# Two-layer graph network with normalised residual updates and edge messages

A Trainium2 kernel in raw Bass, and a series of changes to it. Each change is traced through the code, then its result is given.

The 6250 nodes are held as 49 blocks of 128, handled in seven units of seven blocks, and the edges are handled in groups of 1024, four groups to a body. In each layer the vector and scalar engines normalise `x_sb` into `h_sb` and split it into three bf16 terms in `parts`, so that one-hot matmuls in `gather` and `extra` can fetch source rows beside the indirect DMAs of the gpsimd queue. Each group's weighted rows or GELU messages are then multiplied by one-hot windows of destinations and summed into `sums_sb`. Between the layers, `residual`, `centre`, `normed` and `table_rows` update `x_sb` and `h_sb` unit by unit, in a pipeline over the tensor, scalar and vector engines. Order between engines comes from hand-written semaphores, such as `s_x[u]`, `s_tabc`, `s_parts[layer]` and `s_picked[layer]`, and the waits on them.

## The inputs

The reference program's inputs, by name, type and shape:

~~~text
x: float32 [6250, 64]
src: int32 [200000]
dst: int32 [200000]
edge_attr_64: float32 [200000, 64]
edge_weight: float32 [200000]
L0_gnn_W: float32 [64, 64]
L0_gnn_b: float32 [64]
L1_gnn_W_msg: float32 [128, 64]
L1_gnn_b_msg: float32 [64]
L1_gnn_W_upd: float32 [64, 64]
L1_gnn_b_upd: float32 [64]
L1_gnn_eps: float32 [1]
~~~

## The kernel

This version passes the check below. Parts that the changes do not touch are left out, as marked.

~~~python
import concourse.bass as bass
from concourse import mybir
from contextlib import ExitStack
def two_layer_gnn(
    nc: bass.Bass,
    x: bass.AP,
    src: bass.AP,
    dst: bass.AP,
    edge_attr: bass.AP,
    edge_weight: bass.AP,
    W0: bass.AP,
    b0: bass.AP,
    W_msg: bass.AP,
    b_msg: bass.AP,
    W_upd: bass.AP,
    b_upd: bass.AP,
    eps: bass.AP,
    out: bass.AP,
):
    fp32 = mybir.dt.float32
    i32 = mybir.dt.int32
    u16 = mybir.dt.uint16
# ... lines 23 to 25 left out
    ALU = mybir.AluOpType
    ACT = mybir.ActivationFunctionType
    AX = mybir.AxisListType
    N, D = x.shape
    E = src.shape[0]
    P = 128
    NB = -(-N // P)
    FULL = N // P
    TAIL = N - FULL * P
    KB = 7
    UNITS = NB // KB
    assert UNITS * KB == NB and FULL == NB - 1 and TAIL > 0
    KD = KB * D
    FIRST = UNITS // 2 + 1
    J = 8
    G = P * J
    SLOTS = 4
    NG = -(-E // G)
    NG = -(-NG // SLOTS) * SLOTS
    BODIES = NG // SLOTS
    LAST = NG - 1
    assert (NG - 1) * G < E <= NG * G
    TWICE = NG * G - E
    assert TWICE % J == 0
    WIN = 72
    MAXW = -(-N // WIN)
    DA = D + 1
    HALF = (P, NG - P)
    ROWS2 = (HALF[1] - 1) // 16 * 16
    LN_EPS = 1e-5
    DEG_EPS = 1e-6
    JG = J - 1
    EXTRA = ((1, 1), (1, 1))
    YS = 2
    TWOS = BODIES // 2
    assert BODIES % 2 == 1 and not EXTRA[0][YS // 2] == 0
    JP = [[JG - (s % 2 == 1 and EXTRA[layer][s // 2]) for s in range(SLOTS)] for layer in range(2)]
    JPY = [JP[0], [JP[0][s] - (s == YS) for s in range(SLOTS)]]
    GATHERED = [TWOS * (JPY[0][s] + JPY[1][s]) + JPY[0][s] for s in range(SLOTS)]
    SPLIT = 3
    PAIRS = NG // 2
    PE2 = 2 * P
    PE3 = 3 * P
    h0_table = nc.dram_tensor("h0_table", (N, D), fp32, kind="Internal").ap()
    p1_table = nc.dram_tensor("p1_table", (N, D), fp32, kind="Internal").ap()
    last_src = nc.dram_tensor("last_src", (2, KB, NG, P), i16, kind="Internal").ap()
    QB = (KB + 1) // 2
    BANK = 512
    assert QB * P == BANK and KB * DA <= BANK
    CONSTS = 7
    ctx = ExitStack()
    with ctx:
        def sb(name, shape, dt=fp32):
            return ctx.enter_context(nc.sbuf_tensor(name, shape, dt))
        def sem(name):
            return ctx.enter_context(nc.semaphore(name))
# ... lines 82 to 100 left out
        def prep(flat, n):
            return flat[:, n * 2 * G:(n + 1) * 2 * G].rearrange("p (h e) -> p h e", h=2)
# ... lines 103 to 147 left out
        ps = ctx.enter_context(nc.psum_tensor("ps", [P, 8, 512], fp32))
# ... lines 149 to 237 left out
        def width(layer, i):
            return PE3 if EXTRA[layer][i] else PE2
        def extras(layer, b, i):
            return b * sum(EXTRA[layer]) + sum(EXTRA[layer][0:i + 1])
        def unit(t, u):
            return t[:, u * KB:(u + 1) * KB, :]
        def nodes(u):
            return sums_sb[0:D, u * KB * P:(u + 1) * KB * P].rearrange("f (n p) -> f n p", p=P)
        def block_nodes(n):
            return sums_sb[:, n * P:(n + 1) * P]
        @block.sync
        def _(sp):
# ... lines 250 to 254 left out
            def blocks(table, lo, hi):
                return table[lo * P:hi * P, :].rearrange("(n p) d -> p n d", p=P)
            def load_edges(to, a, loaded):
                sp.dma_start(to[:, 0, :], a[0:P * G].rearrange("(r e) -> r e", e=G)).then_inc(loaded, 16)
                sp.dma_start(to[0:ROWS2, 1, :],
                             a[P * G:(P + ROWS2) * G].rearrange("(r e) -> r e", e=G)).then_inc(loaded, 16)
                sp.dma_start(to[ROWS2:HALF[1] - 1, 1, :],
                             a[(P + ROWS2) * G:LAST * G].rearrange("(r e) -> r e", e=G)).then_inc(loaded, 16)
                sp.dma_start(to[HALF[1] - 1:HALF[1], 1, :],
                             a[E - G:E].rearrange("(r e) -> r e", e=G)).then_inc(loaded, 16)
            def load_x(u):
                if u < UNITS - 1:
                    sp.dma_start(unit(x_sb, u), blocks(x, u * KB, (u + 1) * KB)).then_inc(s_x[u], 16)
                else:
                    sp.dma_start(x_sb[:, u * KB:FULL, :], blocks(x, u * KB, FULL)).then_inc(s_x[u], 16)
                    sp.dma_start(x_sb[0:TAIL, FULL, :], x[FULL * P:N, :]).then_inc(s_x[u], 16)
            for u in range(UNITS - 1):
                load_x(u)
            sp.wait_ge(s_pad, 1)
            load_x(UNITS - 1)
            load_edges(src_raw, src, s_src)
            load_edges(dst_raw, dst, s_dst)
            load_edges(w_raw, edge_weight, s_wt)
            def store(table, u, done):
                if u < UNITS - 1:
                    sp.dma_start(blocks(table, u * KB, (u + 1) * KB), unit(h_sb, u)).then_inc(done, 16)
                else:
                    sp.dma_start(blocks(table, u * KB, FULL), h_sb[:, u * KB:FULL, :]).then_inc(done, 16)
                    sp.dma_start(table[FULL * P:N, :], h_sb[0:TAIL, FULL, :]).then_inc(done, 16)
            def load_bc(layer, q, i):
                v = last_src[1].rearrange("k g e -> k (g e)")[:, bass.ds(q * PE2, PE2)].rearrange(
                    "(a k) n -> a k n", a=1)
                sp.dma_start(src_bc[:, i, :, 0:PE2], v.to_broadcast([P, KB, PE2])).then_inc(s_bc[layer][i], 16)
                if EXTRA[layer][i]:
                    v = last_src[0].rearrange("k g e -> k (g e)")[:, bass.ds(q * PE2 + P, P)].rearrange(
                        "(a k) n -> a k n", a=1)
                    sp.dma_start(src_bc[:, i, :, PE2:PE3], v.to_broadcast([P, KB, P])).then_inc(s_bc[layer][i], 16)
# ... lines 292 to 314 left out
            def load_ea(g, s):
                at = E - G if isinstance(g, int) and g == LAST else g * G
                v = edge_attr[bass.ds(at, G), :].rearrange("(p j) d -> p (j d)", j=J)
                sp.dma_start(ea[:, s, :], v).then_inc(s_ea[s], 16)
            for s in range(SLOTS):
                load_ea(s, s)
            def next_bc(layer, b, s):
                sp.wait_ge(s_pick[layer], 2 * b + (s // 2 + 2))
                load_bc(layer, 2 * b + (s // 2 + 3), (s // 2 + 1) % 2)
            def load_y(c):
                v = last_src[0].rearrange("k g e -> k (g e)")[:, bass.ds((c * (2 * SLOTS) + (SLOTS + YS)) * P, P)]
                sp.dma_start(src_y[:, :, 0:P], v.rearrange("(a k) n -> a k n", a=1).to_broadcast([P, KB, P])
                             ).then_inc(s_bcy, 16)
            sp.wait_ge(s_pick[0], 1)
            load_bc(0, 2, 0)
            sp.wait_ge(s_tabw[0], (UNITS + 1) * 16)
            sp.wait_ge(s_parts[0], UNITS)
            load_y(0)
            with sp.Fori(0, TWOS - 1) as c:
                for s in (0, 2):
                    next_bc(0, c * 2, s)
                next_bc(0, c * 2 + 1, 0)
                sp.wait_ge(s_ypick, c + 1)
                load_y(c + 1)
                next_bc(0, c * 2 + 1, 2)
            for s in (0, 2):
                next_bc(0, BODIES - 3, s)
            next_bc(0, BODIES - 2, 0)
            sp.wait_ge(s_pick[0], PAIRS)
            for i in range(2):
                load_bc(1, i, i)
            sp.wait_ge(s_pad, 2)
            for u in range(UNITS):
                load_x(u)
            sp.wait_ge(s_pick[1], 1)
            load_bc(1, 2, 0)
            for u in range(UNITS):
                sp.wait_ge(s_tabc, u + 1)
                store(p1_table, u, s_tabw[1])
            with sp.Fori(0, BODIES - 2) as b:
                for s in range(SLOTS):
                    sp.wait_ge(s_et, b * SLOTS + (s + 1))
                    load_ea((b + 1) * SLOTS + s, s)
                    if s % 2 == 0:
                        next_bc(1, b, s)
            for s in range(SLOTS):
                sp.wait_ge(s_et, (BODIES - 2) * SLOTS + s + 1)
                load_ea((BODIES - 1) * SLOTS + s, s)
                if s == 0:
# ... lines 364 to 369 left out
        def _(pool):
# ... lines 371 to 385 left out
            for layer, table in ((0, h0_table), (1, p1_table)):
                if layer == 1:
                    pool.wait_ge(s_agg, UNITS)
                    nc.gpsimd.memset(sums_sb[D:DA, :], 0.0).then_inc(s_cleared, 1)
                pool.wait_ge(s_tabw[layer], (UNITS + 1) * 16)
                def gathers(turn, tiles):
                    for s in range(SLOTS):
                        pool.wait_ge(s_const, CONSTS)
                        pool.wait_ge(s_idx[s], turn)
                        pool.wait_ge(s_used[s], turn)
                        if s == 0:
                            pool.sem_inc(s_passed, 1)
                        for j in range(tiles[s]):
                            nc.gpsimd.indirect_dma_start(
                                out=rows[:, s, j, 0:D], out_offset=None, in_=table[:, :],
                                in_offset=bass.IndirectOffsetOnAxis(ap=idx[:, s, j:j + 1].bitcast(u32), axis=0),
                            ).then_inc(s_gat[s], 16)
                if layer == 0:
                    with pool.Fori(0, TWOS) as c:
                        for odd in range(2):
                            gathers(pool.snap(c * 2 + (odd + 1)), JPY[odd])
# ... lines 407 to 412 left out
        def _(act):
            def copy_dw(layer, g, slot):
                if layer == 0:
                    nc.scalar.copy(dw[:, slot, 1, :].unsqueeze(2), w_tab[:, :, bass.ds(g, 1)])
                nc.scalar.copy(dw[:, slot, 0, :].unsqueeze(2), dst_tab[:, :, bass.ds(g, 1)]).then_inc(s_dw[layer], 1)
            def copy_idx(g, s):
                nc.scalar.copy(idx[:, s, :].unsqueeze(2), src_tab[:, :, bass.ds(g, 1)]).then_inc(s_idx[s], 1)
            def square(layer, u):
                act.wait_ge(s_sub[layer], u + 1)
                if u >= 2:
                    act.wait_ge(s_var[layer], u - 1)
                nc.scalar.activation(sq[:, u % 2, :, :], unit(h_sb, u), ACT.Square).then_inc(s_sq[layer], 1)
            def root(layer, u):
                at = slice(u * KB, (u + 1) * KB)
                act.wait_ge(s_var[layer], u + 1)
                nc.scalar.activation(ln_m[:, 2, at], ln_m[:, 1, at], ACT.Sqrt, bias=ln_eps[:, 0:1],
                                     scale=1.0 / D).then_inc(s_std[layer], 1)
            def high(layer, u):
                nc.scalar.copy(unit(parts, u)[:, :, 0:D], unit(h_sb, u)).then_inc(s_hi[layer], 1)
            def middle(layer, u):
                act.wait_ge(s_rest[layer], u + 1)
                nc.scalar.copy(unit(parts, u)[:, :, D:2 * D], sq[:, u % 2, :, :]).then_inc(s_mid[layer], 1)
            def take(first, to, done):
                for half in range(2):
                    r = HALF[half]
                    act.wait_ge(s_tr, first + half + 1)
                    for m in range(2):
                        last = nc.scalar.copy(
                            to[:, 4 * m:4 * m + 4, half * P:half * P + r],
                            psR[half][:, m, :].rearrange("p (j g) -> p j g", g=P)[:, :, 0:r])
                    last.then_inc(done, 1)
            for u in range(UNITS + 1):
                if u < UNITS:
                    square(0, u)
                if u:
                    root(0, u - 1)
            take(0, src_tab, s_srct)
            act.wait_ge(s_srct, 2)
            for s in range(SLOTS):
                copy_idx(s, s)
            for half in range(2):
                r = HALF[half]
                v = src_f[0:r, half, :].rearrange("r (p j) -> r j p", j=J)[:, JG - 1:J, :]
                for k in range(KB):
                    last = nc.scalar.activation(src_last[0:r, half, :, k, :], v, ACT.Copy, bias=-float(k * P))
            last.then_inc(s_last, 1)
            act.wait_ge(s_h[0], UNITS)
            for u in range(UNITS):
                high(0, u)
            take(2, dst_tab, s_dwt)
            for u in range(UNITS):
                middle(0, u)
            take(4, w_tab, s_dwt)
            act.wait_ge(s_tables, 1)
# ... lines 467 to 469 left out
            def hot(layer, b, s):
                act.wait_ge(s_dw[layer], b * SLOTS + (s + 1))
                act.wait_ge(s_done, b * SLOTS + (layer * NG + s + 1))
                for j in range(J):
                    last = nc.scalar.activation(hots[s][:, j, :], iota[:, :], ACT.Abs, scale=-1.0,
                                                bias=dw[:, s, 0, j:j + 1])
                last.then_inc(s_dist[layer], 1)
                act.wait_ge(s_dist[layer], b * SLOTS + (s + 1))
                nc.scalar.activation(hots[s], hots[s], ACT.Relu, scale=-1.0,
                                     bias=1.0).then_inc(s_oh[layer], 1)
            act.wait_ge(s_zero, 1)
            act.wait_ge(s_tabw[0], (UNITS + 1) * 16)
            act.wait_ge(s_parts[0], UNITS)
            def first(c, odd, last_body):
                b = c * 2 + odd
                for s in range(SLOTS):
                    g = b * SLOTS + s
                    hot(0, b, s)
                    act.wait_ge(s_gat[s], c * (16 * (JPY[0][s] + JPY[1][s])) + 16 * (JPY[0][s] + odd * JPY[1][s]))
                    if last_body:
                        copy_idx(s, s)
                    else:
                        copy_idx((b + 1) * SLOTS + s, s)
                    act.wait_ge(s_dw[0], g + 1)
                    act.wait_ge(s_prow[0], g + 2)
                    if s % 2 and EXTRA[0][s // 2]:
                        act.wait_ge(s_xrow[0], extras(0, b, s // 2))
                    if odd and s == YS:
                        act.wait_ge(s_yrow, c + 2)
                    for j in range(J):
                        last = nc.scalar.activation(wrows[s][:, j, :], rows[:, s, j, :], ACT.Copy,
                                                    scale=dw[:, s, 1, j:j + 1])
                    last.then_inc(s_used[s], 1)
                    act.wait_ge(s_done, g + 3)
                    if last_body and s >= 2:
                        copy_dw(1, s - 2, s - 2)
                    else:
                        copy_dw(0, g + 2, (s + 2) % SLOTS)
            with act.Fori(0, TWOS) as c:
                for odd in range(2):
                    first(c, odd, False)
            first(TWOS, 0, True)
            act.wait_ge(s_scale, 1)
            for u in range(UNITS + 3):
                if u >= 3:
                    v = u - 3
                    act.wait_ge(s_ht, v + 1)
                    if v >= 2:
                        act.wait_ge(s_tab, v - 1)
                    nc.scalar.copy(hT[:, v % 2, 0:QB - 1, :], psH[v % 2][:, 0:QB - 1, :])
                    nc.scalar.copy(hT[0:D, v % 2, QB - 1, :], psH[v % 2][0:D, QB - 1, :]).then_inc(s_htc, 1)
                if u < UNITS:
                    square(1, u)
                if 1 <= u <= UNITS:
                    root(1, u - 1)
                if u >= 3:
                    act.wait_ge(s_htc, v + 1)
                    nc.scalar.activation(nodes(v)[:, 0:KB:2, :], hT[0:D, v % 2, :, :], ACT.Copy,
                                         scale=scale1[0:D, 0:1])
                    nc.scalar.activation(nodes(v)[:, 1:KB:2, :], hT[D:P, v % 2, 0:QB - 1, :], ACT.Copy,
                                         scale=scale1[D:P, 0:1]).then_inc(s_seed, 1)
            act.wait_ge(s_picked[0], NG)
            for u in range(UNITS):
                act.wait_ge(s_tabc, u + 1)
                high(1, u)
                if u:
                    middle(1, u - 1)
            middle(1, UNITS - 1)
            def message(b, s):
                act.wait_ge(s_et, b * SLOTS + (s + 1))
                nc.scalar.copy(eT[:, :], psT[:, :]).then_inc(s_etc, 1)
                hot(1, b, s)
                act.wait_ge(s_used[s], b + (1 + BODIES + 1))
                nc.scalar.activation(msgs[s], pre[:, s % 2, :], ACT.Gelu_apprx_tanh).then_inc(s_msg, 1)
            act.wait_ge(s_tabw[1], (UNITS + 1) * 16)
            act.wait_ge(s_parts[1], UNITS)
            with act.Fori(0, BODIES - 1) as b:
                for s in range(SLOTS):
                    message(b, s)
                    act.wait_ge(s_done, b * SLOTS + (NG + s + 3))
                    copy_dw(1, b * SLOTS + (s + 2), (s + 2) % SLOTS)
                    copy_idx((b + 1) * SLOTS + s, s)
            for s in range(SLOTS):
# ... lines 553 to 560 left out
        def _(pe):
            pe.wait_ge(s_const, CONSTS)
            def turn(a, half, to):
                r = HALF[half]
                v = a[0:r, half, :].rearrange("r (p j) -> r j p", j=J)
                for j in range(J):
                    last = nc.tensor.transpose(to[:, j // 4, (j % 4) * P:(j % 4) * P + r],
                                               v[:, j, :], ident[0:r, 0:r])
                last.then_inc(s_tr, 1)
# ... lines 570 to 584 left out
            pe.wait_ge(s_rowf, 1)
            nc.tensor.matmul(psS[:, 0:NG], ones_row[:, :], row_f[:, 0, :],
                             start=True, stop=True).then_inc(s_base_ps, 1)
            pe.wait_ge(s_wt, 64)
            for half in range(2):
                pe.wait_ge(s_dwt, half + 1)
                turn(w_raw, half, psR[half])
            def gather(layer, b, s, shift):
                g = b * SLOTS + (s + shift)
                pair = 2 * b + (s + shift) // 2
                at = (s + shift) % 2 * P
                pe.wait_ge(s_pick[layer], pair + 1)
                if shift:
                    pe.wait_ge(s_prow[layer], g)
                for n in range(NB):
                    last = nc.tensor.matmul(psG[(s + shift) % 2], pick[layer][(s + shift) // 2 % 2][:, n, at:at + P],
                                            parts[:, n, :], start=(n == 0), stop=(n == NB - 1))
                last.then_inc(s_picked[layer], 1)
            def extra(layer, i, half):
                for n in range(half * NB // 2, (half + 1) * NB // 2):
                    last = nc.tensor.matmul(psX, pick[layer][i][:, n, PE2:PE3], parts[:, n, :],
                                            start=(n == 0), stop=(n == NB - 1))
                return last
            def next_gathers(layer, b, s):
                i = (s + 1) // 2 % 2
                if s % 2:
                    gather(layer, b, s, 1)
                    if EXTRA[layer][i]:
                        pe.wait_ge(s_xrow[layer], extras(layer, b + (s + 1) // SLOTS, i) - 1)
                        extra(layer, i, 0)
                else:
                    if EXTRA[layer][i]:
                        extra(layer, i, 1).then_inc(s_xpicked[layer], 1)
                    gather(layer, b, s, 1)
            def gather_y(c):
                pe.wait_ge(s_ypick, c + 1)
                pe.wait_ge(s_yrow, c + 1)
                for n in range(NB):
                    last = nc.tensor.matmul(psY, pick_y[:, n, :], parts[:, n, :], start=(n == 0), stop=(n == NB - 1))
                last.then_inc(s_ypicked, 1)
            def product(layer, s, lhs, width, sets, done):
                for j in range(J):
                    at = j % sets * width
                    last = nc.tensor.matmul(psW[s % 2][at:at + width, :], lhs(j), hots[s][:, j, :],
                                            start=(j < sets), stop=(j >= J - sets))
                last.then_inc(done[layer], 1)
            def window(layer, b, s, lhs, width, sets):
                pe.wait_ge(s_oh[layer], b * SLOTS + (s + 1))
                pe.wait_ge(s_acc[layer], b * SLOTS + (s + 1))
                product(layer, s, lhs, width, sets, s_win)
            def more_flags(b):
                return pe.value_load(row_i[0:1, bass.ds(b * SLOTS, 1), 3], min_val=0, max_val=2 ** SLOTS - 1)
            def more_windows(layer, b, s, lhs, width, sets, more):
                g = b * SLOTS + s
                with pe.If((more & (1 << s)) > 0):
                    count = pe.value_load(row_i[0:1, bass.ds(g, 1), 1], min_val=1, max_val=MAXW)
                    before = pe.value_load(row_i[0:1, bass.ds(g, 1), 2], min_val=0, max_val=MAXW * NG)
                    with pe.Fori(0, count - 1) as i:
                        pe.wait_ge(s_more_oh[layer], before + i + 1)
                        product(layer, s, lhs, width, sets, s_more_win)
            idle = ident[:, :].bitcast(bf16)
            def busy(n):
                for _ in range(n):
                    nc.tensor.matmul(psG[0], idle[:, 0:P], idle[:, 0:SPLIT * D], start=True, stop=True)
            pe.wait_ge(s_parts[0], UNITS)
            pe.wait_ge(s_dwt, 4)
            gather(0, 0, 0, 0)
            if EXTRA[0][0]:
                extra(0, 0, 0)
            pe.wait_ge(s_tables, 1)
            def first(c, odd, last_body):
                b = c * 2 + odd
                for s in range(SLOTS):
                    if not (last_body and s == SLOTS - 1):
                        next_gathers(0, b, s)
                    if odd and s == YS - 2:
                        gather_y(c)
                    if s == 0:
                        more = more_flags(b)
                    if last_body and s == SLOTS - 1:
                        pe.wait_ge(s_prow[0], NG)
                        busy(28)
                    if s % 2:
                        for r in (s - 1, s):
                            pe.wait_ge(s_used[r], b + 2)
                            window(0, b, r, lambda j, r=r: wrows[r][:, j, :], DA, 1)
                        for r in (s - 1, s):
                            more_windows(0, b, r, lambda j, r=r: wrows[r][:, j, :], DA, 1, more)
            with nc.Fori(0, TWOS, engines=(mybir.EngineType.PE,), hint_back_edge=True) as c:
                for odd in range(2):
                    first(c, odd, False)
            first(TWOS, 0, True)
            pe.wait_ge(s_done, NG + SLOTS)
            pe.wait_ge(s_acc[0], NG + 2)
            pe.wait_ge(s_w, 16 * 11)
            def sums_product(u, rows_of, W, width, to):
                for k in range(KB):
                    last = nc.tensor.matmul(to[:, k * width:(k + 1) * width], block_nodes(u * KB + k)[0:rows_of, :], W,
                                            start=True, stop=True)
                return last
            for u in range(UNITS + 4):
                if u < UNITS:
                    if u >= 2:
                        pe.wait_ge(s_x1, u - 1)
                    sums_product(u, DA, W0_sb[:, :], DA, psU[u % 2]).then_inc(s_agg, 1)
                busy(16)
                if 3 <= u < UNITS + 3:
                    v = u - 3
                    pe.wait_ge(s_h[1], v + 1)
                    if v >= 2:
                        pe.wait_ge(s_htc, v - 1)
                    for q in range(QB):
                        w = min(2, KB - 2 * q) * D
                        last = nc.tensor.transpose(psH[v % 2][0:w, q, :],
                                                   unit(h_sb, v)[:, 2 * q:min(2 * q + 2, KB), :].rearrange(
                                                       "p n d -> p (n d)"), ident[:, :])
                    last.then_inc(s_ht, 1)
                if u >= 4:
                    v = u - 4
                    pe.wait_ge(s_htc, v + 1)
                    if v >= 2:
                        pe.wait_ge(s_tabc, v - 1)
                    for q in range(QB):
                        w = min(2, KB - 2 * q) * D
                        last = nc.tensor.matmul(psP[v % 2][:, q * P:q * P + w], hT[0:w, v % 2, q, :],
                                                W1a_sb[0:w, 0:w], start=True, stop=True)
                    last.then_inc(s_tab, 1)
            def edge_transpose(b, s, shift):
                slot = (s + shift) % SLOTS
                g = b * SLOTS + (s + shift)
                pe.wait_ge(s_ea[slot], (b + (s + shift) // SLOTS + 1) * 16)
                if shift:
                    pe.wait_ge(s_etc, g)
                for q in range(J // 2):
                    last = nc.tensor.transpose(psT[:, q * P:(q + 1) * P], ea[:, slot, q * P:(q + 1) * P],
                                               ident[:, :])
                last.then_inc(s_et, 1)
            def edge_product(b, s, shift):
                g = b * SLOTS + (s + shift)
                pe.wait_ge(s_etc, g + 1)
                if shift:
                    pe.wait_ge(s_used[s], b + (1 + BODIES + 1))
                for q in range(J // 2):
                    last = nc.tensor.matmul(psM[:, q * P:(q + 1) * P], eT[:, q * P:(q + 1) * P],
                                            W1b_sb[:, :], start=True, stop=True)
                last.then_inc(s_em, 1)
            pe.wait_ge(s_tabc, UNITS)
            edge_transpose(0, 0, 0)
            pe.wait_ge(s_parts[1], UNITS)
            gather(1, 0, 0, 0)
            if EXTRA[1][0]:
                extra(1, 0, 0)
            edge_product(0, 0, 0)
            def second(b, last_body):
                for s in range(SLOTS):
                    if not (last_body and s == SLOTS - 1):
                        edge_transpose(b, s, 1)
                        if last_body and s == 1:
                            gather(1, b, s, 1)
                        elif not (last_body and s == 2):
                            next_gathers(1, b, s)
                    last_group = last_body and s == SLOTS - 1
                    if last_group:
                        pe.wait_ge(s_prow[1], NG)
                        busy(28)
                    if s % 2:
                        pe.wait_ge(s_msg, b * SLOTS + (s + 1 + 2))
                        for r in (s - 1, s):
                            window(1, b, r, lambda j, r=r: msgs[r][:, j * D:(j + 1) * D], D, 2)
                    if not last_group:
                        edge_product(b, s, 1)
                    if s == 0:
# ... lines 757 to 765 left out
            for u in range(UNITS):
                if u >= 2:
                    pe.wait_ge(s_fin_b, u - 1)
                sums_product(u, P, Wu_sb[:, :], D, psN[u % 2]).then_inc(s_fin_mm, 1)
                busy(5)
        @block.vector
        def _(dve):
            at = [0, 0]
            def meta(ins):
                at[0] += 1
                ins.then_inc(s_dvm, 1)
                dve.wait_ge(s_dvm, at[0])
            def step(ins):
                at[1] += 1
                ins.then_inc(s_ln, 1)
                dve.wait_ge(s_ln, at[1])
# ... lines 782 to 788 left out
            def m(q, u):
                return ln_m[:, q, u * KB:(u + 1) * KB]
            def mb(q, u):
                return m(q, u).unsqueeze(2).to_broadcast([P, KB, D])
            def centre(layer, u):
                step(nc.vector.tensor_reduce(m(0, u), unit(x_sb, u), AX.X, ALU.add))
                nc.vector.scalar_tensor_tensor(out=unit(h_sb, u), in0=mb(0, u), scalar=-1.0 / D,
                                               in1=unit(x_sb, u), op0=ALU.mult,
                                               op1=ALU.add).then_inc(s_sub[layer], 1)
            def variance(layer, u):
                dve.wait_ge(s_sq[layer], u + 1)
                nc.vector.tensor_reduce(m(1, u), sq[:, u % 2, :, :], AX.X, ALU.add).then_inc(s_var[layer], 1)
            def normed(layer, u):
                dve.wait_ge(s_std[layer], u + 1)
                step(nc.vector.reciprocal(m(3, u), m(2, u)))
                nc.vector.scalar_tensor_tensor(out=unit(h_sb, u), in0=unit(h_sb, u), scalar=0.0,
                                               in1=mb(3, u), op0=ALU.max, op1=ALU.mult).then_inc(s_h[layer], 1)
            def rest(layer, u):
                dve.wait_ge(s_hi[layer], u + 1)
                if u >= 2:
                    dve.wait_ge(s_parts[layer], u - 1)
                nc.vector.tensor_tensor(sq[:, u % 2, :, :], unit(h_sb, u), unit(parts, u)[:, :, 0:D],
                                        ALU.subtract).then_inc(s_rest[layer], 1)
            def low(layer, u):
                dve.wait_ge(s_mid[layer], u + 1)
                nc.vector.tensor_tensor(unit(parts, u)[:, :, 2 * D:3 * D], sq[:, u % 2, :, :],
                                        unit(parts, u)[:, :, D:2 * D], ALU.subtract).then_inc(s_parts[layer], 1)
            for u in range(UNITS + 2):
                if u < UNITS:
# ... lines 818 to 865 left out
            def onehots(layer, slot, done):
                nc.vector.tensor_tensor(hots[slot], iota[:, :].unsqueeze(1).to_broadcast([P, J, WIN]),
                                        dw[:, slot, 0, :].unsqueeze(2).to_broadcast([P, J, WIN]),
                                        ALU.is_equal).then_inc(done, 1)
            def sources(layer, i, turn):
                dve.wait_ge(s_bc[layer][i], turn * (32 if width(layer, i) == PE3 else 16))
            def pick_half(layer, i, half):
                w = width(layer, i)
                for c in range(0, FIRST) if half == 0 else range(FIRST, UNITS):
                    last = nc.vector.tensor_scalar(pick[layer][i][:, c * KB:(c + 1) * KB, :], src_bc[:, i, :, 0:w],
                                                   node_f[:, c:c + 1], None, ALU.is_equal)
                if half == 1:
                    last.then_inc(s_pick[layer], 1)
                return last
            def next_pick(layer, b, s):
                if s % 2:
                    dve.wait_ge(s_picked[layer], b * SLOTS + (s + 1))
                    dve.wait_ge(s_pick[layer], 2 * b + (s + 3) // 2)
                    sources(layer, (s + 3) // 2 % 2, b + ((s + 3) // 4 + 1))
                    pick_half(layer, (s + 3) // 2 % 2, 0)
                else:
                    pick_half(layer, (s // 2 + 1) % 2, 1)
            def second_pick(layer):
                dve.wait_ge(s_pick[layer], 1)
                sources(layer, 1, 1)
                pick_half(layer, 1, 0)
            def picked_rows(layer, b, s, shift):
                slot = (s + shift) % SLOTS
                dve.wait_ge(s_picked[layer], b * SLOTS + (s + shift + 1))
                nc.vector.tensor_reduce(rows[:, slot, JG, 0:D], psG[slot % 2].rearrange("p (q d) -> p d q", q=SPLIT),
                                        AX.X, ALU.add).then_inc(s_prow[layer], 1)
            def extra_rows(layer, b, s):
                dve.wait_ge(s_xpicked[layer], extras(layer, b, s // 2))
                nc.vector.tensor_reduce(rows[:, s + 1, JG - 1, 0:D], psX.rearrange("p (q d) -> p d q", q=SPLIT),
                                        AX.X, ALU.add).then_inc(s_xrow[layer], 1)
            def pick_y_part(c, lo, hi):
                if lo == 0:
                    dve.wait_ge(s_bcy, c * 16 + 16)
                for k in range(lo, hi):
                    last = nc.vector.tensor_scalar(pick_y[:, k * KB:(k + 1) * KB, :], src_y[:, :, 0:P],
                                                   node_f[:, k:k + 1], None, ALU.is_equal)
                if hi == UNITS:
                    last.then_inc(s_ypick, 1)
            def y_rows(c):
                dve.wait_ge(s_ypicked, c + 1)
                nc.vector.tensor_reduce(rows[:, YS, JG - 1, 0:D], psY.rearrange("p (q d) -> p d q", q=SPLIT),
                                        AX.X, ALU.add).then_inc(s_yrow, 1)
            def more_flags(b):
                return dve.value_load(row_i[0:1, bass.ds(b * SLOTS, 1), 3], min_val=0, max_val=2 ** SLOTS - 1)
            def base_of(b, s):
                return dve.value_load(row_i[0:1, bass.ds(b * SLOTS + s, 1), 0], min_val=0, max_val=N - 1)
# ... lines 917 to 941 left out
            for u in range(UNITS):
                low(0, u)
                if u + 2 < UNITS:
                    rest(0, u + 2)
            dve.wait_ge(s_tr, 6)
            sources(0, 0, 1)
# ... lines 948 to 951 left out
            picked_rows(0, 0, 0, 0)
            def first(c, odd, last_body):
                b = c * 2 + odd
                for s in range(SLOTS):
                    if not last_body or s == 0:
                        next_pick(0, b, s)
                    if s == 0:
                        more = more_flags(b)
                    if last_body and s == 0:
                        nc.vector.memset(x_sb[:, FULL, :], 0.0).then_inc(s_pad, 1)
                    if s % 2 == 0:
                        base0 = base_of(b, s)
                    else:
                        base1 = base_of(b, s)
                    if last_body and s == 2:
                        pick_half(1, 0, 1)
                    if not (last_body and s == SLOTS - 1):
                        if s % 2 == 0 and EXTRA[0][s // 2]:
                            extra_rows(0, b, s)
                        picked_rows(0, b, s, 1)
                    if odd and s == YS - 1:
                        y_rows(c)
                    if not odd and not last_body and s % 2:
                        pick_y_part(c, s // 2 * (UNITS // 2), UNITS // 2 if s == 1 else UNITS)
                    if last_body and s == 1:
                        dve.wait_ge(s_picked[0], NG - 2)
                        dve.wait_ge(s_pick[0], PAIRS)
                        sources(1, 0, 1)
                        pick_half(1, 0, 0)
                    if s % 2:
                        sums(0, b, s - 1, DA, base0, more)
                        sums(0, b, s, DA, base1, more)
            with dve.Fori(0, TWOS) as c:
                for odd in range(2):
                    first(c, odd, False)
            first(TWOS, 0, True)
            def residual(u):
                dve.wait_ge(s_agg, u + 1)
                dve.wait_ge(s_x[u], 64 if u == UNITS - 1 else 32)
                agg = psU[u % 2].rearrange("p (n f) -> p n f", f=DA)
                step(nc.vector.tensor_scalar_add(deg[:, 0, :], agg[:, :, D], DEG_EPS))
                step(nc.vector.reciprocal(deg[:, 1, :], deg[:, 0, :]))
                step(nc.vector.tensor_tensor(unit(h_sb, u), agg[:, :, 0:D],
                                             deg[:, 1, :].unsqueeze(2).to_broadcast([P, KB, D]), ALU.mult))
                nc.vector.scalar_tensor_tensor(out=unit(x_sb, u), in0=unit(h_sb, u), scalar=0.0, in1=unit(x_sb, u),
                                               op0=ALU.max, op1=ALU.add).then_inc(s_x1, 1)
                dve.wait_ge(s_x1, u + 1)
            def table_rows(u):
                dve.wait_ge(s_tab, u + 1)
                nc.vector.tensor_tensor(unit(h_sb, u), psP[u % 2].rearrange("p (n d) -> p n d", d=D),
                                        bm_bc[:, :].unsqueeze(1).to_broadcast([P, KB, D]), ALU.add).then_inc(s_tabc, 1)
            dve.wait_ge(s_w, 16 * 11)
            nc.vector.tensor_scalar_add(scale1[:, :], eps_sb[:, :], 1.0).then_inc(s_scale, 1)
            dve.wait_ge(s_scale, 1)
            for u in range(UNITS + 4):
                if u < UNITS:
                    residual(u)
                    centre(1, u)
                if 2 <= u < UNITS + 2:
                    normed(1, u - 2)
                if 1 <= u <= UNITS:
                    variance(1, u - 1)
                if u >= 4:
                    table_rows(u - 4)
            dve.wait_ge(s_seed, UNITS)
            dve.wait_ge(s_cleared, 1)
            rest(1, 0)
            for u in range(UNITS):
                if u + 1 < UNITS:
                    rest(1, u + 1)
                low(1, u)
            dve.wait_ge(s_picked[0], NG)
            second_pick(1)
            def message_sum(b, s, shift, whole=False):
                slot = (s + shift) % SLOTS
                g = b * SLOTS + (s + shift)
                dve.wait_ge(s_em, g + 1)
                dve.wait_ge(s_gat[slot], 16 * GATHERED[slot]
                            + (b + (s + shift) // SLOTS + 1) * (16 * JP[1][slot]) + whole * 16 * (J - JP[1][slot]))
                if not whole:
                    dve.wait_ge(s_prow[1], g + 2)
                    if slot % 2 and EXTRA[1][slot // 2]:
                        dve.wait_ge(s_xrow[1], extras(1, b, slot // 2))
                dve.wait_ge(s_msg, g + 1)
                nc.vector.tensor_tensor(pre[:, slot % 2, :].rearrange("p (j d) -> p j d", d=D),
                                        psM.rearrange("p (j d) -> p j d", d=D), rows[:, slot, :, 0:D],
                                        ALU.add).then_inc(s_used[slot], 1)
            picked_rows(1, 0, 0, 0)
            message_sum(0, 0, 0)
            def second(b, last_body):
                for s in range(SLOTS):
                    if not last_body or s == 0:
                        next_pick(1, b, s)
                    if s == 0:
# ... lines 1046 to 1048 left out
                    else:
                        odd = base_of(b, s)
                    if not (last_body and s == SLOTS - 1):
                        whole = last_body and s == 2
                        if s % 2 == 0 and EXTRA[1][s // 2] and not whole:
                            extra_rows(1, b, s)
                        if not whole:
                            picked_rows(1, b, s, 1)
                        message_sum(b, s, 1, whole)
# ... lines 1058 to 1073 left out
_INS = ["x", "src", "dst", "edge_attr_64", "edge_weight", "L0_gnn_W", "L0_gnn_b", "L1_gnn_W_msg",
        "L1_gnn_b_msg", "L1_gnn_W_upd", "L1_gnn_b_upd", "L1_gnn_eps"]
_OUTS = [((6250, 64), "float32")]
def kernel(**inputs):
# ... lines 1078 to 1083 left out
    for name in _INS:
        a = _np.ascontiguousarray(inputs[name])
        arrays[f"in_{name}_dram"] = a
        args.append(nc.dram_tensor(f"in_{name}_dram", a.shape, _mybir.dt.from_np(a.dtype), kind="ExternalInput").ap())
    for i, (shape, dtype) in enumerate(_OUTS):
        dt = _mybir.dt.from_np(_np.dtype(dtype))
        args.append(nc.dram_tensor(f"out_{i}_dram", shape, dt, kind="ExternalOutput").ap())
# ... lines 1091 to 1095 left out
~~~

## The check

Each version is built for the chip and then run in the instruction-level simulator with its race detector on. The run must end, and the outputs must be finite and agree with the reference within bounds. A version can fail by a data race (a PSUM bank conflict among them), a semaphore race, a deadlock, NaN or inf, wrong values, a read of memory that it has not written, or a refusal by the build. The simulator fills memory that was never written with NaN and refuses most reads of bytes that still belong to an earlier tile.

## Change 1, to the kernel above

~~~diff
--- before.py
+++ after.py
@@ -340,12 +340,14 @@
             for s in (0, 2):
                 next_bc(0, BODIES - 3, s)
             next_bc(0, BODIES - 2, 0)
+            sp.wait_ge(s_ypicked, TWOS)
+            for u in range(UNITS - 1):
+                load_x(u)
             sp.wait_ge(s_pick[0], PAIRS)
             for i in range(2):
                 load_bc(1, i, i)
             sp.wait_ge(s_pad, 2)
-            for u in range(UNITS):
-                load_x(u)
+            load_x(UNITS - 1)
             sp.wait_ge(s_pick[1], 1)
             load_bc(1, 2, 0)
             for u in range(UNITS):
@@ -597,6 +599,8 @@
                 if shift:
                     pe.wait_ge(s_prow[layer], g)
                 for n in range(NB):
+                    if not shift and n % KB == 0:
+                        pe.wait_ge(s_parts[layer], n // KB + 1)
                     last = nc.tensor.matmul(psG[(s + shift) % 2], pick[layer][(s + shift) // 2 % 2][:, n, at:at + P],
                                             parts[:, n, :], start=(n == 0), stop=(n == NB - 1))
                 last.then_inc(s_picked[layer], 1)
@@ -646,7 +650,6 @@
             def busy(n):
                 for _ in range(n):
                     nc.tensor.matmul(psG[0], idle[:, 0:P], idle[:, 0:SPLIT * D], start=True, stop=True)
-            pe.wait_ge(s_parts[0], UNITS)
             pe.wait_ge(s_dwt, 4)
             gather(0, 0, 0, 0)
             if EXTRA[0][0]:
@@ -661,11 +664,11 @@
                         gather_y(c)
                     if s == 0:
                         more = more_flags(b)
-                    if last_body and s == SLOTS - 1:
-                        pe.wait_ge(s_prow[0], NG)
-                        busy(28)
                     if s % 2:
                         for r in (s - 1, s):
+                            if last_body and r == SLOTS - 1:
+                                pe.wait_ge(s_prow[0], NG)
+                                busy(28)
                             pe.wait_ge(s_used[r], b + 2)
                             window(0, b, r, lambda j, r=r: wrows[r][:, j, :], DA, 1)
                         for r in (s - 1, s):
@@ -687,7 +690,7 @@
                     if u >= 2:
                         pe.wait_ge(s_x1, u - 1)
                     sums_product(u, DA, W0_sb[:, :], DA, psU[u % 2]).then_inc(s_agg, 1)
-                busy(16)
+                    busy(16)
                 if 3 <= u < UNITS + 3:
                     v = u - 3
                     pe.wait_ge(s_h[1], v + 1)
@@ -730,7 +733,6 @@
                 last.then_inc(s_em, 1)
             pe.wait_ge(s_tabc, UNITS)
             edge_transpose(0, 0, 0)
-            pe.wait_ge(s_parts[1], UNITS)
             gather(1, 0, 0, 0)
             if EXTRA[1][0]:
                 extra(1, 0, 0)
@@ -1013,13 +1015,19 @@
                     variance(1, u - 1)
                 if u >= 4:
                     table_rows(u - 4)
-            dve.wait_ge(s_seed, UNITS)
-            dve.wait_ge(s_cleared, 1)
-            rest(1, 0)
-            for u in range(UNITS):
+                if u == UNITS + 1:
+                    rest(1, 0)
+                    rest(1, 1)
+                if u == UNITS + 2:
+                    low(1, 0)
+            low(1, 1)
+            rest(1, 2)
+            for u in range(2, UNITS):
                 if u + 1 < UNITS:
                     rest(1, u + 1)
                 low(1, u)
+            dve.wait_ge(s_seed, UNITS)
+            dve.wait_ge(s_cleared, 1)
             dve.wait_ge(s_picked[0], NG)
             second_pick(1)
             def message_sum(b, s, shift, whole=False):
~~~

The change moves most second `x_sb` loads earlier, replaces whole `s_parts` waits with per-unit waits in `gather`, moves `busy` calls, and starts layer 1's `rest` and `low` inside the vector loop. Two things are to be checked: whether the `x_sb` bytes are free once `s_ypicked` reaches `TWOS`, and whether `rest(1, 0)` ahead of the last `table_rows` leaves no wait cycle with `high` and `middle`.

Units 0 to 5 of `x_sb` hold blocks 0 to 41. `centre(0, u)` is over by `sp.wait_ge(s_parts[0], UNITS)`, `pick_y` has no reader or writer after the last `gather_y`, and the late memset touches block 48, in unit 6, whose load still follows `s_pad`. Every `load_y` and layer 0 `load_bc` is issued ahead of the new wait, so it is met. `s_x[u]` gets 16 + 16, and 32 + 32 for unit 6, as `residual` asks.

By `rest(1, 0)` in vector pass 8, `normed(1, 6)` and `table_rows(4)` have run, so `s_h[1]` is 7 and `s_tabc` 5. The transposes and the scalar loop can finish, and `high(1, 0)` to `high(1, 2)` need counts 1 to 3. The two `rest` calls release `middle(1, 0)` and `middle(1, 1)`, and these release the two `low` calls. `table_rows(5)` and `table_rows(6)` need `s_htc` 6 and 7 and `s_tabc` 4 and 5, all present.

`gather` awaits `s_parts` 1 to 7 before reading each unit, and `extra` follows it. `busy(28)` still follows `s_prow[0]` at `NG`.

Verdict: it passes the check.

Result: the version passed the check.

## Change 2, on top of change 1

~~~diff
--- before.py
+++ after.py
@@ -512,31 +512,48 @@
                     first(c, odd, False)
             first(TWOS, 0, True)
             act.wait_ge(s_scale, 1)
-            for u in range(UNITS + 3):
+            def copy_hT(v):
+                act.wait_ge(s_ht, v + 1)
+                if v >= 2:
+                    act.wait_ge(s_tab, v - 1)
+                    act.wait_ge(s_seed, v - 1)
+                nc.scalar.copy(hT[:, v % 2, 0:QB - 1, :], psH[v % 2][:, 0:QB - 1, :])
+                nc.scalar.copy(hT[0:D, v % 2, QB - 1, :], psH[v % 2][0:D, QB - 1, :]).then_inc(s_htc, 1)
+            def seed(v):
+                act.wait_ge(s_htc, v + 1)
+                nc.scalar.activation(nodes(v)[:, 0:KB:2, :], hT[0:D, v % 2, :, :], ACT.Copy,
+                                     scale=scale1[0:D, 0:1])
+                nc.scalar.activation(nodes(v)[:, 1:KB:2, :], hT[D:P, v % 2, 0:QB - 1, :], ACT.Copy,
+                                     scale=scale1[D:P, 0:1]).then_inc(s_seed, 1)
+            def high_of(u):
+                act.wait_ge(s_tabc, u + 1)
+                high(1, u)
+            act.wait_ge(s_picked[0], NG)
+            for u in range(UNITS):
                 if u >= 3:
-                    v = u - 3
-                    act.wait_ge(s_ht, v + 1)
-                    if v >= 2:
-                        act.wait_ge(s_tab, v - 1)
-                    nc.scalar.copy(hT[:, v % 2, 0:QB - 1, :], psH[v % 2][:, 0:QB - 1, :])
-                    nc.scalar.copy(hT[0:D, v % 2, QB - 1, :], psH[v % 2][0:D, QB - 1, :]).then_inc(s_htc, 1)
-                if u < UNITS:
-                    square(1, u)
-                if 1 <= u <= UNITS:
+                    copy_hT(u - 3)
+                if u >= UNITS - 2:
+                    high_of(u - (UNITS - 2))
+                square(1, u)
+                if u:
                     root(1, u - 1)
                 if u >= 3:
-                    act.wait_ge(s_htc, v + 1)
-                    nc.scalar.activation(nodes(v)[:, 0:KB:2, :], hT[0:D, v % 2, :, :], ACT.Copy,
-                                         scale=scale1[0:D, 0:1])
-                    nc.scalar.activation(nodes(v)[:, 1:KB:2, :], hT[D:P, v % 2, 0:QB - 1, :], ACT.Copy,
-                                         scale=scale1[D:P, 0:1]).then_inc(s_seed, 1)
-            act.wait_ge(s_picked[0], NG)
-            for u in range(UNITS):
-                act.wait_ge(s_tabc, u + 1)
-                high(1, u)
-                if u:
-                    middle(1, u - 1)
-            middle(1, UNITS - 1)
+                    seed(u - 3)
+            copy_hT(UNITS - 3)
+            root(1, UNITS - 1)
+            copy_hT(UNITS - 2)
+            seed(UNITS - 3)
+            copy_hT(UNITS - 1)
+            middle(1, 0)
+            middle(1, 1)
+            high_of(2)
+            high_of(3)
+            seed(UNITS - 2)
+            for u in range(2, UNITS):
+                middle(1, u)
+                if u + 2 < UNITS:
+                    high_of(u + 2)
+            seed(UNITS - 1)
             def message(b, s):
                 act.wait_ge(s_et, b * SLOTS + (s + 1))
                 nc.scalar.copy(eT[:, :], psT[:, :]).then_inc(s_etc, 1)
@@ -690,7 +707,7 @@
                     if u >= 2:
                         pe.wait_ge(s_x1, u - 1)
                     sums_product(u, DA, W0_sb[:, :], DA, psU[u % 2]).then_inc(s_agg, 1)
-                    busy(16)
+                busy(16)
                 if 3 <= u < UNITS + 3:
                     v = u - 3
                     pe.wait_ge(s_h[1], v + 1)
~~~

The change reorders the scalar engine's layer 1 work into `copy_hT`, `seed` and `high_of`, adds an `s_seed` wait, and runs `busy(16)` in every pass again. Two things are to be checked: whether each `s_tabc`, `s_ht` and `s_rest` wait can be met in the new order, and whether `seed(v - 2)` has read its half of `hT` before `copy_hT(v)` writes it.

`high_of(0)` and `high_of(1)` stand in scalar passes 5 and 6 and need `table_rows(0)` and `table_rows(1)`, from vector passes 4 and 5. Those vector passes need `square` and `root` through scalar passes 3 and 4, and `copy_hT(0)` and `copy_hT(1)`, all issued earlier. `copy_hT(6)` needs `normed(1, 6)`, whose `root(1, 6)` precedes it. `rest(1, 0)` and `rest(1, 1)` then find `s_hi[1]` at 2 and release the first two `middle` calls. From unit 2 on, `rest(1, u)` needs `high_of(u)` and `low(1, u - 2)`, and neither needs any `middle` past `middle(1, u - 1)`, so no circle closes.

`hT` has two halves chosen by `v % 2`. Each `seed` adds one to `s_seed`, in the order 0 to 6, so `act.wait_ge(s_seed, v - 1)` holds `copy_hT(v)` until `seed(v - 2)` is done. Seeds 0 to 3 are issued in passes 3 to 6, and `seed(4)` directly ahead of `copy_hT(6)`, so every such wait can be met.

`busy(16)` writes `psG[0]` after `s_prow[0]` reached `NG` and before `gather(1, 0, 0, 0)`.

Verdict: it passes the check.

Result: the version passed the check.

## Change 3, on top of change 1

~~~diff
--- before.py
+++ after.py
@@ -340,14 +340,12 @@
             for s in (0, 2):
                 next_bc(0, BODIES - 3, s)
             next_bc(0, BODIES - 2, 0)
-            sp.wait_ge(s_ypicked, TWOS)
-            for u in range(UNITS - 1):
-                load_x(u)
             sp.wait_ge(s_pick[0], PAIRS)
             for i in range(2):
                 load_bc(1, i, i)
             sp.wait_ge(s_pad, 2)
-            load_x(UNITS - 1)
+            for u in range(UNITS):
+                load_x(u)
             sp.wait_ge(s_pick[1], 1)
             load_bc(1, 2, 0)
             for u in range(UNITS):
@@ -650,6 +648,7 @@
             def busy(n):
                 for _ in range(n):
                     nc.tensor.matmul(psG[0], idle[:, 0:P], idle[:, 0:SPLIT * D], start=True, stop=True)
+            pe.wait_ge(s_parts[0], UNITS)
             pe.wait_ge(s_dwt, 4)
             gather(0, 0, 0, 0)
             if EXTRA[0][0]:
@@ -690,7 +689,7 @@
                     if u >= 2:
                         pe.wait_ge(s_x1, u - 1)
                     sums_product(u, DA, W0_sb[:, :], DA, psU[u % 2]).then_inc(s_agg, 1)
-                    busy(16)
+                busy(16)
                 if 3 <= u < UNITS + 3:
                     v = u - 3
                     pe.wait_ge(s_h[1], v + 1)
~~~

The change returns all second `x_sb` loads to after `s_pad` reaches 2, restores the `s_parts[0]` wait on the tensor engine, and runs `busy(16)` in every pass. Two things are to be checked: whether each `s_x[u]` reaches the count `residual` awaits without a wait cycle, and whether the extra `busy` writes to `psG[0]` fall where no gather result there is still to be read.

`s_x[u]` receives 16 + 16 counts for units 0 to 5 and 32 + 32 for unit 6, which are the 32 and 64 in `residual`. The second loads stand behind `s_pick[0]` at `PAIRS` and `s_pad` at 2. `next_bc(0, BODIES - 2, 0)` loads the final pair, `PAIRS - 1`, ahead of both waits, and the vector engine finishes that pick and issues the memset at `s == 0` of the last body. Both precede `residual` in its program, so the counts arrive and no circle closes.

Tensor passes 7 to 10 now also write `psG[0]`. The loop follows `pe.wait_ge(s_prow[0], NG)`, so all layer 0 reads of `psG[0]` by `picked_rows` are over. `gather(1, 0, 0, 0)` comes after the loop; the Trainium skill's page "TensorE: Matmul & The Clock Gate" states that matmuls complete in program order, and its first one has `start=True`.

The restored `s_parts[0]` wait adds no dependence: `s_dwt` at 4 follows every `middle(0, u)`, and `gather` itself asks for count 7 at `n` = 42.

Verdict: it passes the check.

Result: the version passed the check.

## Change 4, to the kernel above

~~~diff
--- before.py
+++ after.py
@@ -730,7 +730,6 @@
                 last.then_inc(s_em, 1)
             pe.wait_ge(s_tabc, UNITS)
             edge_transpose(0, 0, 0)
-            pe.wait_ge(s_parts[1], UNITS)
             gather(1, 0, 0, 0)
             if EXTRA[1][0]:
                 extra(1, 0, 0)
~~~

The change removes the tensor engine's wait for `s_parts[1]` to reach `UNITS` ahead of `gather(1, 0, 0, 0)`. Two things are to be checked: whether the remaining waits order that gather's reads of `parts` after `high`, `middle` and `low` have written every unit for layer 1, and whether `extra(1, 0, 0)` likewise reads only finished layer 1 units of `parts`.

`gather(1, 0, 0, 0)` now stands behind `s_tabc` at `UNITS`, the `s_ea[0]` wait of `edge_transpose`, and `s_pick[1]` at 1. `s_pick[1]` reaches 1 in the last body of layer 0. `s_tabc` reaches 7 with `table_rows(6)`, which writes `h_sb` and nothing of `parts`.

The layer 1 writers of `parts` come later. The scalar engine issues `high(1, 0)` after its whole loop, and the tensor engine's knowledge of that engine ends at `s_htc` 7, inside the loop. The vector engine reaches `rest(1, 0)` only after `table_rows(6)` and `dve.wait_ge(s_seed, UNITS)`, and all seven `low(1, u)` follow. No remaining tensor wait names `s_hi[1]`, `s_mid[1]` or `s_parts[1]`. At `n` = 0 the first matmul reads `parts[:, 0, :]` unordered against `high(1, 0)`, which writes columns 0 to `D` of unit 0.

`EXTRA[1][0]` is 1, so `extra(1, 0, 0)` reads blocks 0 to 23 just as unguarded. It is queued behind the gather, whose first matmul meets the race. A chip too could multiply layer 0's leftover terms.

Verdict: it fails with a data race.

Result: the version failed with a data race.

~~~text
RaceCondition: Single-core race (core 0)
READ(parts) without proper synchronization with prior op WRITE(parts) which is Activation instruction #4023, but this READ is only synchronized with Activation instructions through #4020.
Prior Instruction I-1570 : ACT TensorCopy wait:S[table1_copied]>=1 out=[dt.bfloat16@parts_set:[[9408, 128], [192, 7], [1, 64]]] in=[dt.float32@h_sb_set:[[3136, 128], [1, 448]]]  update:S[high_part1]++1
Current Instruction I-4101 :  PE Matmult wait:S[pick1_ready]>=1 out=[dt.float32@ps_set+1536:[[4096, 128], [1, 192]]] in=[dt.bfloat16@parts_set:[[9408, 128], [1, 192]], dt.bfloat16@pick_all_set:[[37632, 128], [1, 128]]] start_tensor_calc=True stop_tensor_calc=False tile_size=(128, 128) tile_position=(0, 0) 
~~~

## Change 5, on top of change 2

~~~diff
--- before.py
+++ after.py
@@ -616,8 +616,6 @@
                 if shift:
                     pe.wait_ge(s_prow[layer], g)
                 for n in range(NB):
-                    if not shift and n % KB == 0:
-                        pe.wait_ge(s_parts[layer], n // KB + 1)
                     last = nc.tensor.matmul(psG[(s + shift) % 2], pick[layer][(s + shift) // 2 % 2][:, n, at:at + P],
                                             parts[:, n, :], start=(n == 0), stop=(n == NB - 1))
                 last.then_inc(s_picked[layer], 1)
@@ -707,7 +705,7 @@
                     if u >= 2:
                         pe.wait_ge(s_x1, u - 1)
                     sums_product(u, DA, W0_sb[:, :], DA, psU[u % 2]).then_inc(s_agg, 1)
-                busy(16)
+                    busy(16)
                 if 3 <= u < UNITS + 3:
                     v = u - 3
                     pe.wait_ge(s_h[1], v + 1)
~~~

The change removes the per-unit `s_parts` waits from `gather` for both layers and runs `busy(16)` only in passes with `u < UNITS`. Two things are to be checked: whether `s_pick[0]` orders `gather(0, 0, 0, 0)` after every `low(0, u)` write to `parts`, and whether `s_pick[1]` and `s_tabc` order `gather(1, 0, 0, 0)` after every `low(1, u)` write.

All seven `low(0, u)` precede `sources(0, 0, 1)` on the vector engine, the wait for the columns that the first pick compares. The Trainium skill's page "PSUM — Partial Sum Buffer" calls that engine's queue strict FIFO, so `s_pick[0]` at 1 follows `low(0, 6)`. `gather(0, 0, 0, 0)` reads finished units.

In layer 1, `s_pick[1]` reaches 1 in the last body of `first`, ahead of every `high(1, u)`, and orders nothing here. `pe.wait_ge(s_tabc, UNITS)` follows `table_rows(6)` in vector pass 10. `low(1, 0)` stands in pass 9, so unit 0 is finished. `low(1, 1)`, the first to wait for `middle(1, 1)`, stands after the loop, behind `table_rows(6)`. Of unit 1, only `high(1, 1)` is covered, through `rest(1, 1)` in pass 8.

Matmuls 0 to 6 therefore read unit 0 in order. At `n` = 7 the gather reads unit 1, whose columns `D` to `2 * D` are written by `middle(1, 1)` with nothing to order the two. A chip could multiply layer 0's leftover terms. `extra(1, 0, 0)` is as exposed, but comes later.

Verdict: it fails with a data race.

Result: the version failed with a data race.

~~~text
RaceCondition: Single-core race (core 0)
READ(parts) without proper synchronization with prior op WRITE(parts) which is Activation instruction #4022, but this READ is only synchronized with Activation instructions through #4021.
Prior Instruction I-1576 : ACT TensorCopy wait:S[rest_part1]>=2 out=[dt.bfloat16@parts_set+1408:[[9408, 128], [192, 7], [1, 64]]] in=[dt.float32@sq_set+448:[[896, 128], [1, 448]]]  update:S[middle_part1]++1
Current Instruction I-4049 :  PE Matmult out=[dt.float32@ps_set+1536:[[4096, 128], [1, 192]]] in=[dt.bfloat16@parts_set+1344:[[9408, 128], [1, 192]], dt.bfloat16@pick_all_set+2688:[[37632, 128], [1, 128]]] start_tensor_calc=False stop_tensor_calc=False tile_size=(128, 128) tile_position=(0, 0) 
~~~
